# Moving the load of the first half of x out of the batch loop's opening block, into the setup's last block and the tail of the previous batch

A Trainium2 kernel in raw Bass, reviewed for correctness before it was run.

## The reference

~~~python
import numpy as np
import jax
import jax.numpy as jnp
def _softmax(x, axis=-1):
    return jax.nn.softmax(x, axis=axis)
def _gelu(x):
    return jax.nn.gelu(x, approximate=True)
def _silu(x):
    return jax.nn.silu(x)
def _sigmoid(x):
    return jax.nn.sigmoid(x)
def _layernorm(x, axis=-1, eps=1e-05):
    m = jnp.mean(x, axis=axis, keepdims=True)
    v = jnp.var(x, axis=axis, keepdims=True)
    return (x - m) / jnp.sqrt(v + eps)
def _scatter_add(tgt, idx, src, axis=0):
    return tgt.at[idx].add(src)
def _segment_sum(src, seg, n):
    return jax.ops.segment_sum(src, seg, n)
kernel_name = 'mk_pixart_seq_d2_seqx_r4_8fe15a'
def setup_inputs(seed: int=0):
    np.random.seed(seed)
    _w = jnp.asarray
    def _rec_inputs():
        import jax
        import jax.numpy as jnp
        _rk = jax.random.key(seed)
        x = -0.0003929 + 0.9999 * jax.random.normal(jax.random.fold_in(_rk, 1), (4, 1024, 256), jnp.float32)
        _lenS = 1024 - jax.random.randint(jax.random.fold_in(_rk, 7), (4,), 0, max(1, 1024 // 4) + 1, jnp.int32)
        _lenS2 = 77 - jax.random.randint(jax.random.fold_in(_rk, 8), (4,), 0, max(1, 77 // 4) + 1, jnp.int32)
        _ctx_1024P = jax.random.normal(jax.random.fold_in(_rk, 11), (4, 16, 256), jnp.float32)
        _ctx_1024c = jax.random.dirichlet(jax.random.fold_in(_rk, 511), 0.3 * jnp.ones((16,), jnp.float32), (4, 77))
        _ctx_1024t = jnp.einsum('bsk,bkd->bsd', _ctx_1024c, _ctx_1024P)
        _ctx_1024t = _ctx_1024t * jax.lax.rsqrt(jnp.mean(jnp.square(_ctx_1024t)) + 1e-12) * 0.953939
        ctx_1024 = -1.39393e-06 + 0.999914 * (_ctx_1024t + 0.3 * jax.random.normal(jax.random.fold_in(_rk, 611), (4, 77, 256), jnp.float32))
        cond_1024 = -0.00920427 + 1.00102 * jax.random.normal(jax.random.fold_in(_rk, 12), (4, 256), jnp.float32)
        _validS = jnp.arange(1024)[None, :] < _lenS[:, None]
        _validS2 = jnp.arange(77)[None, :] < _lenS2[:, None]
        _causal = jnp.tril(jnp.ones((1024, 1024), dtype=bool))
        mask_BxS2_bf1 = jnp.ones((4, 77), dtype=bool)
        mask_SxS_bk0 = jnp.logical_not(jnp.broadcast_to(_validS[0:1, :], (1024, 1024)))
        return (x, ctx_1024, cond_1024, mask_BxS2_bf1, mask_SxS_bk0)
    x, ctx_1024, cond_1024, mask_BxS2_bf1, mask_SxS_bk0 = _rec_inputs()
    def _L0_xcond_setup():
        import jax, jax.numpy as jnp
        import numpy as np
        EPS = 1e-05
        def _ada_ln(x, c, W_ss, b_ss):
            mu = jnp.mean(x, axis=-1, keepdims=True)
            var = jnp.mean((x - mu) ** 2, axis=-1, keepdims=True)
            h = (x - mu) / jnp.sqrt(var + EPS)
            ss = jax.nn.silu(c) @ W_ss + b_ss
            scale, bias = jnp.split(ss, 2, axis=-1)
            return (1.0 + scale)[:, None, :] * h + bias[:, None, :]
        key = jax.random.key(seed)
        ks = jax.random.split(key, 12)
        B, Lq, Lkv, H = (8, 512, 128, 256)
        s = 0.02
        return {'x_q': jax.random.normal(ks[0], (B, Lq, H), jnp.float32), 'x_kv': jax.random.normal(ks[1], (B, Lkv, H), jnp.float32), 't_vec': jax.random.normal(ks[2], (B, H), jnp.float32), 'Wq': jax.random.normal(ks[3], (H, H), jnp.float32) * s, 'bq': jnp.zeros((H,), jnp.float32), 'Wkv': jax.random.normal(ks[4], (H, 2 * H), jnp.float32) * s, 'bkv': jnp.zeros((2 * H,), jnp.float32), 'Wp': jax.random.normal(ks[5], (H, H), jnp.float32) * s, 'bp': jnp.zeros((H,), jnp.float32), 'Wss_q': jax.random.normal(ks[6], (H, 2 * H), jnp.float32) * s, 'bss_q': jnp.zeros((2 * H,), jnp.float32), 'Wss_kv': jax.random.normal(ks[7], (H, 2 * H), jnp.float32) * s, 'bss_kv': jnp.zeros((2 * H,), jnp.float32)}
    _L0_xcond_all = _L0_xcond_setup()
    _L0_xcond_in = {k: v for k, v in _L0_xcond_all.items() if k in ('Wq', 'bq', 'Wkv', 'bkv', 'Wp', 'bp', 'Wss_q', 'bss_q', 'Wss_kv', 'bss_kv')}
    del _L0_xcond_all
    def _L1_xcond_setup():
        import jax, jax.numpy as jnp
        import numpy as np
        B, N, D, H, LC = (2, 256, 256, 16, 77)
        HD = D // H
        BLOCK = 16
        ROPE_BASE = 10000.0
        EPS = 1e-05
        def _block_diff_mask(n, block_size):
            idx = np.arange(2 * n)
            q = idx[:, None]
            kv = idx[None, :]
            fq = q >= n
            fkv = kv >= n
            bq = np.where(fq, (q - n) // block_size, q // block_size)
            bkv = np.where(fkv, (kv - n) // block_size, kv // block_size)
            block_diagonal = (bq == bkv) & (fq == fkv)
            offset_block_causal = (bq > bkv) & fkv & ~fq
            block_causal = (bq >= bkv) & fq & fkv
            return jnp.asarray(block_diagonal | offset_block_causal | block_causal)
        def _rope_tables(n):
            inv_freq = 1.0 / ROPE_BASE ** (np.arange(0, HD, 2, dtype=np.float32) / HD)
            freqs = np.outer(np.arange(n, dtype=np.float32), inv_freq)
            emb = np.concatenate([freqs, freqs], axis=-1)
            cos = jnp.asarray(np.cos(emb), jnp.float32)[None, :, None, :]
            sin = jnp.asarray(np.sin(emb), jnp.float32)[None, :, None, :]
            return (cos, sin)
        def _ln(x, w):
            xf = x.astype(jnp.float32)
            mu = jnp.mean(xf, axis=-1, keepdims=True)
            var = jnp.mean(jnp.square(xf - mu), axis=-1, keepdims=True)
            y = (xf - mu) * jax.lax.rsqrt(var + EPS)
            return y * w[None, None, :]
        def _apply_rope(t, cos, sin):
            t1, t2 = jnp.split(t, 2, axis=-1)
            rot = jnp.concatenate([-t2, t1], axis=-1)
            return t * cos + rot * sin
        def _attn(q, k, v, mask):
            scale = 1.0 / np.sqrt(HD)
            s = jnp.einsum('bqhd,bkhd->bhqk', q, k) * scale
            s = jnp.where(mask, s, jnp.finfo(s.dtype).min)
            a = jax.nn.softmax(s, axis=-1)
            return jnp.einsum('bhqk,bkhd->bqhd', a, v)
        key = jax.random.key(seed)
        ks = jax.random.split(key, 16)
        w = lambda k, shp: jax.random.normal(k, shp, jnp.float32) * 0.02
        inp = {'x': jax.random.normal(ks[0], (B, 2 * N, D), jnp.float32), 'cond_global': jax.random.normal(ks[1], (B, D), jnp.float32), 'cond_tokens': jax.random.normal(ks[2], (B, LC, D), jnp.float32), 'adaLN_W': w(ks[3], (D, 9 * D)), 'adaLN_b': w(ks[4], (9 * D,)), 'norm1_w': jnp.ones((D,), jnp.float32), 'qkv_W': w(ks[5], (D, 3 * D)), 'attn_out_W': w(ks[6], (D, D)), 'normc_w': jnp.ones((D,), jnp.float32), 'cq_W': w(ks[7], (D, D)), 'ck_W': w(ks[8], (D, D)), 'cv_W': w(ks[9], (D, D)), 'co_W': w(ks[10], (D, D)), 'norm2_w': jnp.ones((D,), jnp.float32), 'mlp_W1': w(ks[11], (D, 4 * D)), 'mlp_b1': w(ks[12], (4 * D,)), 'mlp_W2': w(ks[13], (4 * D, D)), 'mlp_b2': w(ks[14], (D,)), 'cond_kv_mask': jnp.ones((B, LC), bool), 'attn_mask': _block_diff_mask(N, BLOCK)}
        return inp
    _L1_xcond_all = _L1_xcond_setup()
    _L1_xcond_in = {k: v for k, v in _L1_xcond_all.items() if k in ('adaLN_W', 'adaLN_b', 'norm1_w', 'qkv_W', 'attn_out_W', 'normc_w', 'cq_W', 'ck_W', 'cv_W', 'co_W', 'norm2_w', 'mlp_W1', 'mlp_b1', 'mlp_W2', 'mlp_b2')}
    del _L1_xcond_all
    return {'x': x, 'ctx_1024': ctx_1024, 'cond_1024': cond_1024, 'mask_BxS2_bf1': mask_BxS2_bf1, 'mask_SxS_bk0': mask_SxS_bk0, 'L0_xcond_Wq': _L0_xcond_in['Wq'], 'L0_xcond_bq': _L0_xcond_in['bq'], 'L0_xcond_Wkv': _L0_xcond_in['Wkv'], 'L0_xcond_bkv': _L0_xcond_in['bkv'], 'L0_xcond_Wp': _L0_xcond_in['Wp'], 'L0_xcond_bp': _L0_xcond_in['bp'], 'L0_xcond_Wss_q': _L0_xcond_in['Wss_q'], 'L0_xcond_bss_q': _L0_xcond_in['bss_q'], 'L0_xcond_Wss_kv': _L0_xcond_in['Wss_kv'], 'L0_xcond_bss_kv': _L0_xcond_in['bss_kv'], 'L1_xcond_adaLN_W': _L1_xcond_in['adaLN_W'], 'L1_xcond_adaLN_b': _L1_xcond_in['adaLN_b'], 'L1_xcond_norm1_w': _L1_xcond_in['norm1_w'], 'L1_xcond_qkv_W': _L1_xcond_in['qkv_W'], 'L1_xcond_attn_out_W': _L1_xcond_in['attn_out_W'], 'L1_xcond_normc_w': _L1_xcond_in['normc_w'], 'L1_xcond_cq_W': _L1_xcond_in['cq_W'], 'L1_xcond_ck_W': _L1_xcond_in['ck_W'], 'L1_xcond_cv_W': _L1_xcond_in['cv_W'], 'L1_xcond_co_W': _L1_xcond_in['co_W'], 'L1_xcond_norm2_w': _L1_xcond_in['norm2_w'], 'L1_xcond_mlp_W1': _L1_xcond_in['mlp_W1'], 'L1_xcond_mlp_b1': _L1_xcond_in['mlp_b1'], 'L1_xcond_mlp_W2': _L1_xcond_in['mlp_W2'], 'L1_xcond_mlp_b2': _L1_xcond_in['mlp_b2']}
def reference(x, ctx_1024, cond_1024, mask_BxS2_bf1, mask_SxS_bk0, L0_xcond_Wq, L0_xcond_bq, L0_xcond_Wkv, L0_xcond_bkv, L0_xcond_Wp, L0_xcond_bp, L0_xcond_Wss_q, L0_xcond_bss_q, L0_xcond_Wss_kv, L0_xcond_bss_kv, L1_xcond_adaLN_W, L1_xcond_adaLN_b, L1_xcond_norm1_w, L1_xcond_qkv_W, L1_xcond_attn_out_W, L1_xcond_normc_w, L1_xcond_cq_W, L1_xcond_ck_W, L1_xcond_cv_W, L1_xcond_co_W, L1_xcond_norm2_w, L1_xcond_mlp_W1, L1_xcond_mlp_b1, L1_xcond_mlp_W2, L1_xcond_mlp_b2):
    import jax
    import jax.numpy as jnp
    def _L0_xcond_ref(x_q, x_kv, t_vec, Wq, bq, Wkv, bkv, Wp, bp, Wss_q, bss_q, Wss_kv, bss_kv):
        import jax, jax.numpy as jnp
        import numpy as np
        EPS = 1e-05
        def _ada_ln(x, c, W_ss, b_ss):
            mu = jnp.mean(x, axis=-1, keepdims=True)
            var = jnp.mean((x - mu) ** 2, axis=-1, keepdims=True)
            h = (x - mu) / jnp.sqrt(var + EPS)
            ss = jax.nn.silu(c) @ W_ss + b_ss
            scale, bias = jnp.split(ss, 2, axis=-1)
            return (1.0 + scale)[:, None, :] * h + bias[:, None, :]
        B, Lq, H = x_q.shape
        Lkv = x_kv.shape[1]
        nh = 16
        dh = H // nh
        xq = _ada_ln(x_q, t_vec, Wss_q, bss_q)
        xkv = _ada_ln(x_kv, t_vec, Wss_kv, bss_kv)
        q = (xq @ Wq + bq).reshape(B, Lq, nh, dh)
        kv = (xkv @ Wkv + bkv).reshape(B, Lkv, 2, nh, dh)
        k = kv[:, :, 0]
        v = kv[:, :, 1]
        scores = jnp.einsum('bqhd,bkhd->bhqk', q, k) / jnp.sqrt(jnp.float32(dh))
        attn = jax.nn.softmax(scores, axis=-1)
        out = jnp.einsum('bhqk,bkhd->bqhd', attn, v).reshape(B, Lq, H)
        return x_q + (out @ Wp + bp)
    def _L1_xcond_ref(x, cond_global, cond_tokens, adaLN_W, adaLN_b, norm1_w, qkv_W, attn_out_W, normc_w, cq_W, ck_W, cv_W, co_W, norm2_w, mlp_W1, mlp_b1, mlp_W2, mlp_b2, cond_kv_mask, attn_mask):
        import jax, jax.numpy as jnp
        import numpy as np
        B, N, D, H, LC = (2, 256, 256, 16, 77)
        HD = D // H
        BLOCK = 16
        ROPE_BASE = 10000.0
        EPS = 1e-05
        def _block_diff_mask(n, block_size):
            idx = np.arange(2 * n)
            q = idx[:, None]
            kv = idx[None, :]
            fq = q >= n
            fkv = kv >= n
            bq = np.where(fq, (q - n) // block_size, q // block_size)
            bkv = np.where(fkv, (kv - n) // block_size, kv // block_size)
            block_diagonal = (bq == bkv) & (fq == fkv)
            offset_block_causal = (bq > bkv) & fkv & ~fq
            block_causal = (bq >= bkv) & fq & fkv
            return jnp.asarray(block_diagonal | offset_block_causal | block_causal)
        def _rope_tables(n):
            inv_freq = 1.0 / ROPE_BASE ** (np.arange(0, HD, 2, dtype=np.float32) / HD)
            freqs = np.outer(np.arange(n, dtype=np.float32), inv_freq)
            emb = np.concatenate([freqs, freqs], axis=-1)
            cos = jnp.asarray(np.cos(emb), jnp.float32)[None, :, None, :]
            sin = jnp.asarray(np.sin(emb), jnp.float32)[None, :, None, :]
            return (cos, sin)
        def _ln(x, w):
            xf = x.astype(jnp.float32)
            mu = jnp.mean(xf, axis=-1, keepdims=True)
            var = jnp.mean(jnp.square(xf - mu), axis=-1, keepdims=True)
            y = (xf - mu) * jax.lax.rsqrt(var + EPS)
            return y * w[None, None, :]
        def _apply_rope(t, cos, sin):
            t1, t2 = jnp.split(t, 2, axis=-1)
            rot = jnp.concatenate([-t2, t1], axis=-1)
            return t * cos + rot * sin
        def _attn(q, k, v, mask):
            scale = 1.0 / np.sqrt(HD)
            s = jnp.einsum('bqhd,bkhd->bhqk', q, k) * scale
            s = jnp.where(mask, s, jnp.finfo(s.dtype).min)
            a = jax.nn.softmax(s, axis=-1)
            return jnp.einsum('bhqk,bkhd->bqhd', a, v)
        b, s, d = x.shape
        n = s // 2
        mod = (cond_global @ adaLN_W + adaLN_b)[:, None, :]
        sh_msa, sc_msa, g_msa, sh_x, sc_x, g_x, sh_mlp, sc_mlp, g_mlp = jnp.split(mod, 9, axis=-1)
        x_norm = _ln(x, norm1_w) * (1 + sc_msa) + sh_msa
        cos, sin = _rope_tables(n)
        def qkv(h):
            t = (h @ qkv_W).reshape(b, n, 3, H, HD)
            q, k, v = (t[:, :, 0], t[:, :, 1], t[:, :, 2])
            return (_apply_rope(q, cos, sin), _apply_rope(k, cos, sin), v)
        q1, k1, v1 = qkv(x_norm[:, :n])
        q2, k2, v2 = qkv(x_norm[:, n:])
        q = jnp.concatenate([q1, q2], axis=1)
        k = jnp.concatenate([k1, k2], axis=1)
        v = jnp.concatenate([v1, v2], axis=1)
        self_out = _attn(q, k, v, attn_mask[None, None]).reshape(b, s, d) @ attn_out_W
        x = x + g_msa * self_out
        xc = _ln(x, normc_w) * (1 + sc_x) + sh_x
        qc = (xc @ cq_W).reshape(b, s, H, HD)
        kc = (cond_tokens @ ck_W).reshape(b, LC, H, HD)
        vc = (cond_tokens @ cv_W).reshape(b, LC, H, HD)
        cross = _attn(qc, kc, vc, cond_kv_mask[:, None, None, :]).reshape(b, s, d) @ co_W
        x = x + g_x * cross
        xm = _ln(x, norm2_w) * (1 + sc_mlp) + sh_mlp
        h = jax.nn.gelu(xm @ mlp_W1 + mlp_b1, approximate=True)
        mlp_out = h @ mlp_W2 + mlp_b2
        return x + g_mlp * mlp_out
    x = _L0_xcond_ref(x, ctx_1024, cond_1024, L0_xcond_Wq, L0_xcond_bq, L0_xcond_Wkv, L0_xcond_bkv, L0_xcond_Wp, L0_xcond_bp, L0_xcond_Wss_q, L0_xcond_bss_q, L0_xcond_Wss_kv, L0_xcond_bss_kv)
    x = _L1_xcond_ref(x, cond_1024, ctx_1024, L1_xcond_adaLN_W, L1_xcond_adaLN_b, L1_xcond_norm1_w, L1_xcond_qkv_W, L1_xcond_attn_out_W, L1_xcond_normc_w, L1_xcond_cq_W, L1_xcond_ck_W, L1_xcond_cv_W, L1_xcond_co_W, L1_xcond_norm2_w, L1_xcond_mlp_W1, L1_xcond_mlp_b1, L1_xcond_mlp_W2, L1_xcond_mlp_b2, mask_BxS2_bf1, mask_SxS_bk0)
    return x
_drawn_inputs = setup_inputs
def setup_inputs(seed=0):
    import zlib
    import numpy as np
    out = dict(_drawn_inputs(seed))
    spreads = {'L0_xcond_bq': (0.0, 2.0),
     'L0_xcond_bkv': (0.0, 0.1),
     'L0_xcond_bp': (0.0, 0.1),
     'L0_xcond_bss_q': (0.0, 0.8),
     'L0_xcond_bss_kv': (0.0, 0.649),
     'L1_xcond_norm1_w': (1.0, 0.6),
     'L1_xcond_normc_w': (1.0, 0.6),
     'L1_xcond_norm2_w': (1.0, 0.6)}
    factors = {'L0_xcond_Wq': 8.0,
     'L0_xcond_Wss_q': 8.0,
     'L1_xcond_adaLN_b': 8.0,
     'L1_xcond_qkv_W': 3.203,
     'L1_xcond_attn_out_W': 3.174,
     'L1_xcond_cq_W': 8.0,
     'L1_xcond_ck_W': 8.0,
     'L1_xcond_cv_W': 3.406,
     'L1_xcond_co_W': 3.347,
     'L1_xcond_mlp_b1': 26.587,
     'L1_xcond_mlp_b2': 8.0}
    for name, (base, spread) in spreads.items():
        noise = np.random.default_rng([zlib.crc32(name.encode()), seed]).standard_normal(out[name].shape)
        drawn = base * np.exp(spread * noise) if base else spread * noise
        out[name] = jnp.asarray(drawn.astype(out[name].dtype))
    for name, factor in factors.items():
        out[name] = (out[name] * factor).astype(out[name].dtype)
    return out
~~~

## The kernel before

This version passed the check below.

Parts that the change does not touch are left out, as marked.

~~~python
from contextlib import ExitStack
import concourse.bass as bass
from concourse import mybir
F32 = mybir.dt.float32
BF16 = mybir.dt.bfloat16
U8 = mybir.dt.uint8
I32 = mybir.dt.int32
ALU = mybir.AluOpType
ACT = mybir.ActivationFunctionType
AX_X = mybir.AxisListType.X
P = 128
B, S, D = 4, 1024, 256
C = D // P
T = S // P
HALF = 512
NH, HD = 16, 16
LC = 77
FF = 4 * D
EPS = 1e-5
SCALE = HD ** -0.5
MASKED = -1e30
N_SLOT = 6
Q_SLOTS = (0, 0, 1, 0, 2, 1)
K_SLOTS = (0, 1, 0, 2, 0, 1)
BIAS_ROW = N_SLOT * HD
MAX_ROWS = BIAS_ROW + 1
STACK = MAX_ROWS + 3
CONST_COLS = dict(ident=(0, P), cos=(P, S // 2), sin=(P + S // 2, S // 2),
                  before=(P + S, T), iota=(P + S + T, T), tile=(P + S + 2 * T, 1))
CONST_N = P + S + 2 * T + 1
VEC_ROWS = {}
# ... lines 32 to 36 left out
N_VEC = _at
N_MOD = 26
NORMS = dict(q0=(0, 2), kv0=(4, 6), n1=(10, 8), nc=(16, 14), n2=(22, 20))
GATES = dict(msa=12, x=18, mlp=24)
# ... lines 41 to 47 left out
class Signal:
    def __init__(self, sem):
        self.sem, self.at = sem, 0
    def reserve(self, n):
        start = self.at
        self.at += n
        return start
def build(nc, a, out):
    ctx = ExitStack()
    with ctx:
        def sb(name, shape, dt=F32):
            return ctx.enter_context(nc.sbuf_tensor(name, shape, dt))
# ... lines 60 to 117 left out
        k_ctx_dram = nc.dram_tensor("k_ctx_stacks", (STACK, NH, B * 2 * P), BF16, kind="Internal").ap()
        ps = ctx.enter_context(nc.psum_tensor("ps", [P, 8, HALF], F32))
        signals = []
        def signal(name):
            s = Signal(ctx.enter_context(nc.semaphore(name)))
# ... lines 123 to 125 left out
        late_loads = signal("late_loads")
        x_loaded = [signal("x_loaded_0"), signal("x_loaded_1")]
        stored = signal("stored")
        k_stacked = signal("k_stacked")
        q_stacked = [signal("q_stacked_0"), signal("q_stacked_1")]
# ... lines 131 to 182 left out
        def context_norm(x_tiles, n_tiles, norm_scale, norm_shift, dst, n_groups, group_cols):
            per_group = n_tiles // n_groups
            st0, va0, rs0 = stats_ready.reserve(2), var_ready.reserve(1), rstd_ready.reserve(1)
            xh0, xt0 = xhat_ready.reserve(n_tiles), xT_transposed.reserve(2 * n_groups)
            xa0, xd0 = xT_ready.reserve(n_groups), xT_dve.reserve(n_groups)
            with nc.Block() as block:
                @block.vector
# ... lines 190 to 240 left out
        def norm(half, i, x_wait):
            st0, va0, rs0 = stats_ready.reserve(2), var_ready.reserve(1), rstd_ready.reserve(1)
            xh0, xt0, xr0 = xhat_ready.reserve(4), xT_transposed.reserve(1), xT_ready.reserve(2)
            tiles = range(4 * half, 4 * half + 4)
            four = slice(4 * half, 4 * half + 4)
# ... lines 246 to 273 left out
            def act(act):
                act.wait_ge(xT_transposed.sem, xt0 + 1)
                for c in range(C):
                    nc.scalar.activation(xT[:, c, half * HALF:(half + 1) * HALF], ps[:, 2 * half + c, :],
                                         ACT.Identity, bias=affine_b[:, i, 1, c:c + 1],
                                         scale=affine_b[:, i, 0, c:c + 1]).then_inc(xT_ready.sem, 1)
            return Stage(dve=dve, pool=pool, pe=pe, act=act, done=xr0 + 2, xhat_done=xh0 + 4,
                         transposed=xt0 + 1)
        def add_bias(half, after, row):
            bi0 = biased.reserve(1)
            def pool(pool):
                pool.wait_ge(xhat_ready.sem, after.xhat_done)
# ... lines 286 to 289 left out
        def parts_of(half, rest, parts, source):
            hi0, re0, mi0 = (s.reserve(C) for s in (high_ready, rest_ready, middle_ready))
            low = k_low_ready if parts is k_parts else low_ready
            lo0 = low.reserve(C)
            cols = slice(half * HALF, (half + 1) * HALF)
            def act_high(act, wait):
                for m in range(C):
# ... lines 297 to 328 left out
        def stack_q(sp, half, parts):
            cols = slice(half * HALF, (half + 1) * HALF)
            for part, ready in enumerate(parts.ready):
                sp.wait_ge(*ready)
# ... lines 333 to 336 left out
        def query(half, w, bias, after):
            pr0 = product.reserve(C)
            sk0 = q_stacked[half].reserve(16 * N_SLOT * C)
            parts = parts_of(half, q_rest, q_parts, lambda m: (ps[:, 4 + 2 * half + m, :], bias(m)))
            def pe(pe):
                pe.wait_ge(xT_ready.sem, after.done)
                for m in range(C):
                    for c in range(C):
                        last = nc.tensor.matmul(ps[:, 4 + 2 * half + m, :], w[:, c, m * P:(m + 1) * P],
                                                xT[:, c, half * HALF:(half + 1) * HALF],
                                                start=(c == 0), stop=(c == C - 1))
                    last.then_inc(product.sem, 1)
# ... lines 349 to 352 left out
        def scores_max(half, k_of, keys, mask_tile, running, free):
            n = 8
            sc0, mt0 = scores_ready.reserve(n), max_taken.reserve(n)
            view = ps[:].rearrange("p (u b) (h k) -> p u (b h) k", u=4, h=4)
            dst = tile_max if running else neg_max
# ... lines 358 to 380 left out
        def turn_max(half, taken):
            tu0, hi0 = max_turned.reserve(1), max_high.reserve(1)
            re0, mi0, lo0 = max_rest1.reserve(1), max_middle.reserve(1), max_low.reserve(1)
            sk0 = q_stacked[half].reserve(48)
            rows = NH * T // 2
            bank = ps[0:rows, 4 + 2 * half, 0:P]
# ... lines 387 to 413 left out
        def weigh(half, k_of, v, mask_tile, add_to, q_ready, free):
            ke0, ex0, pv0 = keyed_ready.reserve(NH // 2), exp_done.reserve(NH // 2), pv_done.reserve(4)
            rd0, no0 = recip_done.reserve(2 * C if add_to == "last" else C), normed.reserve(C)
            or0 = o_read.reserve(C if add_to == "last" else 0)
            read, read0 = (o_read, or0) if add_to == "last" else (normed, no0)
            cols = slice(half * HALF, (half + 1) * HALF)
            def pe(pe):
                def products(quad):
# ... lines 422 to 469 left out
                        dve.wait_ge(recip_done.sem, rd0 + 2 * g + 1)
                        nc.vector.reciprocal(sums[:, g, cols], sums[:, g, cols]).then_inc(recip_done.sem, 1)
                        dve.wait_ge(o_read.sem, or0 + g + 1)
                        dve.wait_ge(recip_done.sem, rd0 + 2 * g + 2)
                        nc.vector.tensor_tensor(xT[:, g, cols], xT[:, g, cols], sums[:, g, cols], ALU.mult)\
                            .then_inc(normed.sem, 1)
                    elif add_to:
                        nc.vector.tensor_tensor(sums[:, g, cols], sums[:, g, cols], total, ALU.add)\
                            .then_inc(recip_done.sem, 1)
                        nc.vector.tensor_tensor(xT[:, g, cols], xT[:, g, cols], o, ALU.add)\
                            .then_inc(normed.sem, 1)
                    else:
                        nc.vector.reciprocal(inverse[:, g, :], total).then_inc(recip_done.sem, 1)
                        dve.wait_ge(recip_done.sem, rd0 + g + 1)
                        nc.vector.tensor_tensor(xT[:, g, cols], o, inverse[:, g, :], ALU.mult)\
                            .then_inc(normed.sem, 1)
            return Stage(pe=pe, act=act, dve=dve, done=no0 + C)
        def project_back(half, act_in, weights, n_chunks, wait_input, wait_bias):
            pr0, xr0 = out_product.reserve(2), x_ready.reserve(2)
            def pe(pe):
                wait_input(pe)
                for k in range(2):
                    for r in range(2):
                        for c in range(n_chunks):
                            last = nc.tensor.matmul(ps[:, 2 * half + k, r * D:(r + 1) * D], act_in(c, 2 * k + r),
                                                    weights[:, c, :], start=(c == 0), stop=(c == n_chunks - 1))
                    last.then_inc(out_product.sem, 1)
            def dve(dve):
                if wait_bias is not None:
                    dve.wait_ge(biased.sem, wait_bias)
                for k in range(2):
                    dve.wait_ge(out_product.sem, pr0 + k + 1)
                    two = x[:, 4 * half + 2 * k:4 * half + 2 * k + 2, :].rearrange("p t d -> p (t d)")
                    nc.vector.tensor_tensor(two, two, ps[:, 2 * half + k, :], ALU.add).then_inc(x_ready.sem, 1)
            return Stage(pe=pe, dve=dve, done=xr0 + 2)
        def xT_tile(half):
            return lambda c, k: xT[:, c, half * HALF + k * P:half * HALF + (k + 1) * P]
        ada_w = arena_a[:, 0:C * 18 * P].rearrange("p (c n) -> p c n", c=C)
        ss_q = arena_a[:, 4608:5632].rearrange("p (c n) -> p c n", c=C)
        ss_kv = arena_a[:, 5632:6656].rearrange("p (c n) -> p c n", c=C)
        w_kv = arena_r[:, 0:1024].rearrange("p (c n) -> p c n", c=C)
        w_ck = arena_r[:, 1024:1536].rearrange("p (c n) -> p c n", c=C)
        w_cv = arena_r[:, 1536:2048].rearrange("p (c n) -> p c n", c=C)
        cT_norm = arena_r[:, 2048:3072].rearrange("p (c n) -> p c n", c=C)
        cT_raw = arena_r[:, 3072:4096].rearrange("p (c n) -> p c n", c=C)
        kc = arena_r[:, 4096:6144].rearrange("p (c b l k) -> p c b l k", c=C, b=B, l=2)
        kc_flat = arena_r[:, 4096:6144].rearrange("p (c n) -> p c n", c=C)
        kc_parts = k_parts
        mask_raw = arena_r[:, 6144:8192].bitcast(U8).rearrange("p (t k) -> p t k", t=T)
        k_ctx_all = arena_a[:, :].bitcast(BF16).rearrange("p (h k) -> p h k", h=NH)
        ctx_tok = x[:, 0:B, :]
        temps = arena_r[:, 8192:10240].rearrange("p (c s) -> p c s", c=C)
        vec_rows = temps[0:N_VEC, 0, 0:P]
        cond = temps[0:B, 0, 128:128 + D]
        ctx_mask = temps[:, 1, 0:B * LC // 4].bitcast(U8).rearrange("p (b k) -> p b k", b=B)
        condT = temps[:, 0, 512:512 + C * B].rearrange("p (c b) -> p c b", c=C)
        siluT = temps[:, 0, 544:544 + C * B].rearrange("p (c b) -> p c b", c=C)
        expT = temps[:, 0, 576:576 + C * B].rearrange("p (c b) -> p c b", c=C)
        mod = temps[:, 0, 640:640 + N_MOD * B].rearrange("p (j b) -> p j b", j=N_MOD)
        bv_row = temps[:, 0, 768:768 + D]
        any_ctx = temps[:, 1, 128:128 + B]
        key_bias = temps[:, 1, 256:768].bitcast(BF16).rearrange("p (b l k) -> p b l k", b=B, l=2)
        any_q = temps[:, 1, 800:800 + T]
        none_q = temps[:, 1, 816:816 + T]
        keep = temps[:, 1, 832:832 + T]
        seen = temps[:, 1, 848:848 + T * T].rearrange("p (t k) -> p t k", t=T)
        list_tmp = temps[:, 1, 920:920 + 24]
        bias_nat = xT[:].rearrange("p c s -> p (c s)").bitcast(BF16).rearrange("p (t k) -> p t k", t=4)
        with nc.Block() as block:
            @block.sync
            def _(sp):
                def load(dst, src, signal=loads):
                    sp.dma_start(dst[:], src).then_inc(signal.sem, 16)
                    signal.at += 16
                load(const[:], a["shape_consts"])
# ... lines 545 to 767 left out
                pe.wait_ge(dve_done.sem, 22)
                nc.tensor.matmul(ps[0:T, 1, 0:1], constant("before")[0:T, :], list_tmp[0:T, 1:2], start=True, stop=True)\
                    .then_inc(pe_done.sem, 1)
                pe.wait_ge(dve_done.sem, 24)
                nc.tensor.matmul(ps[0:1, 2, 0:1], constant("iota")[0:T, 1:2], list_tmp[0:T, 1:2], start=True, stop=True)
                nc.tensor.matmul(ps[0:1, 2, 1:1 + T], constant("tile")[0:T, :], list_tmp[0:T, 8:8 + T], start=True,
                                 stop=True).then_inc(pe_done.sem, 1)
            dve_done.at, pe_done.at = 25, 10
        for q4 in range(2):
            with nc.Block() as block:
                d0, p0 = dve_done.reserve(3), pe_done.reserve(8)
                @block.vector
                def _(dve):
                    for t in range(4):
                        tt = 4 * q4 + t
                        last = nc.vector.tensor_scalar(bias_nat[:, t, :], mask_raw[:, tt, :], 1.0, none_q[:, tt:tt + 1],
                                                       ALU.subtract, ALU.mult)
                    last.then_inc(dve_done.sem, 1)
                    for j in range(T):
                        dve.wait_ge(pe_done.sem, p0 + j + 1)
                        last = nc.vector.tensor_copy(mask_bias[:, j, q4 * HALF:(q4 + 1) * HALF],
                                                     ps[:, j % 8, :].bitcast(BF16)[:, 0:HALF])
                @block.tensor
                def _(pe):
                    pe.wait_ge(dve_done.sem, d0 + 1)
                    for j in range(T):
                        for t in range(4):
                            last = nc.tensor.transpose(ps[:, j % 8, :].bitcast(BF16)[:, t * P:(t + 1) * P],
                                                       bias_nat[:, t, j * P:(j + 1) * P], ident_bf[:])
                        last.then_inc(pe_done.sem, 1)
                dve_done.at = d0 + 1
        with nc.Block() as block:
            d0, p0, a0 = dve_done.at, pe_done.at, act_done.at
            @block.sync
            def _(sp):
                sp.wait_ge(k_stacked.sem, k_stacked.at)
                sp.dma_start(k_ctx_dram, k_ctx_all[0:STACK]).then_inc(stored.sem, 16)
                sp.wait_ge(stored.sem, 16)
            @block.scalar
            def _(act):
                for t in range(T):
                    if t >= 2:
                        act.wait_ge(pe_done.sem, p0 + t - 1)
                    nc.scalar.activation(spread[:, t % 2, :], any_q[:, t:t + 1].to_broadcast([P, P]), ACT.Copy)\
                        .then_inc(act_done.sem, 1)
            @block.tensor
            def _(pe):
                for t in range(T):
                    pe.wait_ge(act_done.sem, a0 + t + 1)
                    nc.tensor.matmul(ps[:, t // 4, (t % 4) * P:(t % 4 + 1) * P], spread[:, t % 2, :], ident, start=True,
                                     stop=True).then_inc(pe_done.sem, 1)
            @block.vector
            def _(dve):
                dve.wait_ge(pe_done.sem, p0 + T)
                for half in range(2):
                    for k, table in enumerate((cos_k, sin_k)):
                        nc.vector.tensor_tensor(rope_q[:, k, half * HALF:(half + 1) * HALF], ps[:, half, :], table,
                                                ALU.mult)
        clear_signals()
        first_tile = nc.values_load(tile_list[0:1, 1:2], min_val=0, max_val=T - 1)
        n_tiles = nc.values_load(tile_list[0:1, 0:1], min_val=1, max_val=T)
        with nc.Fori(0, B) as b:
            def gate_weights():
                gs0, gr0, ga0 = gate_spread.reserve(8), gate_rows.reserve(4), gated.reserve(4)
                def act(act):
                    for i in range(4):
                        for c in range(C):
                            if i >= 1:
                                act.wait_ge(gate_rows.sem, gr0 + i)
                            nc.scalar.activation(spread[:, c, :], gates_b[:, i, c:c + 1].to_broadcast([P, P]),
                                                 ACT.Copy).then_inc(gate_spread.sem, 1)
                def pe(pe):
                    for i in range(4):
                        for c in range(C):
                            pe.wait_ge(gate_spread.sem, gs0 + C * i + c + 1)
                            at = c * P
# ... lines 844 to 856 left out
                return Stage(act=act, pe=pe, dve=dve, done=ga0 + 4)
            def finish(weighs, outs, norms):
                def pe(pe):
                    weighs[0].pe(pe)
# ... lines 861 to 863 left out
                def dve(dve):
                    weighs[0].dve(dve)
                    weighs[1].dve(dve)
                    outs[0].dve(dve)
                    norms[0].dve(dve)
                    outs[1].dve(dve)
                    norms[1].dve(dve)
                return Stage(pe=pe, dve=dve)
            def cross_attention(layer, norms, w_query, bias, weights, row, extra, next_norm):
                rows = [add_bias(u, norms[u], row) for u in range(2)] if row is not None else [None, None]
                queries = [query(u, w_query, bias, norms[u]) for u in range(2)]
                def k_of(h, rows, n):
                    return k_ctx[0:rows, h, layer * P:layer * P + n]
# ... lines 877 to 898 left out
                def pe(pe):
                    norms[0].pe(pe)
                    queries[0].pe(pe)
                    norms[1].pe(pe)
                    queries[1].pe(pe)
                    if extra is not None:
# ... lines 905 to 912 left out
                def act(act):
                    norms[0].act(act)
                    queries[0].act_high(act)
                    norms[1].act(act)
                    queries[0].act_middle(act)
                    queries[1].act_high(act)
# ... lines 919 to 960 left out
            def key_stack(h, rows):
                return k_self[0:rows, h, :]
            def self_inputs(norms):
                ro0, ra0, mo0 = rope_step.reserve(8), rope_added.reserve(8), moved.reserve(4)
                pr0 = product.reserve(12)
                k_sets = [parts_of(u, k_rest, k_parts, None) for u in range(2)]
                q_sets = [parts_of(u, q_rest, q_parts, None) for u in range(2)]
                def chunks(pe, u, at):
                    for m in range(C):
                        for c in range(C):
                            last = nc.tensor.matmul(ps[:, 4 + 2 * u + m, :], w_qkv[:, c, at + m * P:at + (m + 1) * P],
                                                    xT[:, c, u * HALF:(u + 1) * HALF],
                                                    start=(c == 0), stop=(c == C - 1))
                        last.then_inc(product.sem, 1)
# ... lines 975 to 983 left out
                def pe(pe):
                    norms[0].pe(pe)
                    pe.wait_ge(xT_ready.sem, norms[0].done)
                    chunks(pe, 0, D)
                    values(pe, 0)
                    norms[1].pe(pe)
                    pe.wait_ge(xT_ready.sem, norms[1].done)
                    chunks(pe, 1, D)
                    pe.wait_ge(rope_step.sem, ro0 + 2)
# ... lines 993 to 996 left out
                def rope(dve, n):
                    is_q, u, m = n // 4, n // 2 % 2, n % 2
                    cols = slice(u * HALF, (u + 1) * HALF)
                    dst = (q_rest if is_q else k_rest)[:, m, cols]
                    cos, sin = (rope_q[:, 0, cols], rope_q[:, 1, cols]) if is_q else (cos_k, sin_k)
# ... lines 1002 to 1009 left out
                def rope_add(pool, n):
                    is_q, u, m = n // 4, n // 2 % 2, n % 2
                    dst = (q_rest if is_q else k_rest)[:, m, u * HALF:(u + 1) * HALF]
                    pool.wait_ge(rope_step.sem, ro0 + n + 1)
                    nc.gpsimd.tensor_tensor(dst, dst, turned[:, m, :], ALU.subtract if m == 0 else ALU.add)\
# ... lines 1015 to 1042 left out
                    pool.wait_ge(product.sem, pr0 + 12)
                    nc.gpsimd.memset(xT[:], 0.0)
                def move_v(act, u):
                    for k in (2 * u, 2 * u + 1):
                        act.wait_ge(product.sem, pr0 + v_at[u] + k % 2 + 1)
                        nc.scalar.activation(v_self[:, 2 * k:2 * k + 2, :].rearrange("p t d -> p (t d)"),
                                             ps[:, k, :], ACT.Copy).then_inc(moved.sem, 1)
                def act(act):
                    norms[0].act(act)
                    move_v(act, 0)
                    norms[1].act(act)
                    k_sets[0].act_high(act, turned_wait(0))
                    k_sets[1].act_high(act, turned_wait(2))
                    k_sets[0].act_middle(act)
                    q_sets[0].act_high(act, turned_wait(4))
                    k_sets[1].act_middle(act)
                    move_v(act, 1)
                    q_sets[0].act_middle(act)
                    q_sets[1].act_high(act, turned_wait(6))
                    q_sets[1].act_middle(act)
                def sp(sp):
                    stack_key_tile(sp, first_tile, k_sets)
                    for u in range(2):
                        stack_q(sp, u, q_sets[u])
                def free_max(u):
                    def wait(pe):
                        pe.wait_ge(k_stacked.sem, 16 * N_SLOT * C)
                        pe.wait_ge(q_stacked[u].sem, stacks_at[u])
                        if u == 0:
                            pe.wait_ge(moved.sem, mo0 + 4)
                    return wait
                stacks_at = [q_stacked[u].reserve(16 * N_SLOT * C) + 16 * N_SLOT * C for u in range(2)]
                maxes = [scores_max(u, key_stack, P, biases(first_tile), False, free_max(u)) for u in range(2)]
                return Stage(pe=pe, act=act, dve=dve, pool=pool, sp=sp), maxes
            with nc.Block() as block:
                gates_of = gate_weights()
                norms = [norm(u, 0, None) for u in range(2)]
                for u in range(2):
                    x_loaded[u].reserve(16)
                loads.reserve(32)
                first, after = cross_attention(0, norms, w_q, lambda m: vcol("bq", m), w_p, bp_row,
                                                     gates_of, 2)
                inputs, first_max = self_inputs(after)
                turns = [turn_max(u, first_max[u].done) for u in range(2)]
                @block.tensor
                def _(pe):
                    first.pe(pe)
                    inputs.pe(pe)
                    first_max[0].pe(pe, 0, 8)
                    first_max[1].pe(pe, 0, 4)
                    turns[0].pe(pe)
                    first_max[1].pe(pe, 4, 8)
                    turns[1].pe(pe)
                @block.scalar
                def _(act):
                    first.act(act)
                    inputs.act(act)
                    turns[0].act(act)
                    turns[1].act(act)
                @block.vector
                def _(dve):
                    nc.vector.tensor_copy(affine_b[:].rearrange("p n k c -> p (n k c)"),
                                          affine[:, bass.ds(b, 1)].rearrange("p o n k c -> p (o n k c)"))
                    nc.vector.tensor_copy(gates_b[:].rearrange("p n c -> p (n c)"),
                                          gates[:, bass.ds(b, 1)].rearrange("p o n c -> p (o n c)"))
                    for u in range(2):
                        dve.wait_ge(x_loaded[u].sem, 16)
                        norms[u].dve(dve)
                    first.dve(dve)
                    inputs.dve(dve)
                    first_max[0].dve(dve, 0, 8)
                    first_max[1].dve(dve, 0, 4)
                    turns[0].dve(dve)
                    first_max[1].dve(dve, 4, 8)
                    turns[1].dve(dve)
                @block.gpsimd
                def _(pool):
                    pad_v(nc.gpsimd, 0, v_ctx[:, bass.ds(b, 1), 0, :].rearrange("p o d -> p (o d)"))
                    norms[0].pool(pool)
                    norms[1].pool(pool)
                    first.pool(pool)
                    inputs.pool(pool)
                    turns[0].pool(pool)
                    turns[1].pool(pool)
                @block.sync
                def _(sp):
                    for u in range(2):
                        sp.dma_start(x[:, 4 * u:4 * u + 4, :],
                                     a["x"][b, u * HALF:(u + 1) * HALF, :].rearrange("(t p) d -> p t d", p=P))\
                            .then_inc(x_loaded[u].sem, 16)
                    sp.dma_start(q_stack[BIAS_ROW:BIAS_ROW + 1].rearrange("o u h s -> o (u h s)"), ones_row[:])\
                        .then_inc(loads.sem, 16)
                    sp.dma_start(k_ctx[0:STACK], k_ctx_dram[:, :, bass.ds(b * (2 * P), 2 * P)]).then_inc(loads.sem, 16)
                    first.sp(sp)
                    inputs.sp(sp)
                    for u in range(2):
                        turns[u].sp(sp)
                    for u in range(2):
                        sp.wait_ge(q_stacked[u].sem, turns[u].done)
            clear_signals()
            with nc.If(n_tiles > 1):
                with nc.Fori(1, n_tiles) as i:
                    j = nc.values_load(tile_list[0:1, bass.ds(i + 1, 1)], min_val=0, max_val=T - 1)
                    with nc.Block() as block:
                        maxes = [scores_max(u, key_stack, P, biases(j), True,
                                            lambda pe: pe.wait_ge(k_stacked.sem, 16 * N_SLOT * C)) for u in range(2)]
                        @block.sync
                        def _(sp):
                            stack_key_tile(sp, j)
                        @block.tensor
                        def _(pe):
                            maxes[0].pe(pe, 0, 8)
                            maxes[1].pe(pe, 0, 8)
                        @block.vector
                        def _(dve):
                            for u in range(2):
                                maxes[u].dve(dve, 0, 8)
                                dve.wait_ge(max_taken.sem, maxes[u].done)
                                nc.vector.tensor_tensor(neg_max[:, u], neg_max[:, u], tile_max[:, u], ALU.min)
                    clear_signals()
                with nc.Block() as block:
                    turns = [turn_max(u, None) for u in range(2)]
                    @block.tensor
                    def _(pe):
                        turns[0].pe(pe)
                        turns[1].pe(pe)
                    @block.scalar
# ... lines 1170 to 1187 left out
                with nc.Fori(1, n_tiles) as i:
                    j = nc.values_load(tile_list[0:1, bass.ds(i + 1, 1)], min_val=0, max_val=T - 1)
                    with nc.Block() as block:
                        pa0 = pool_done.reserve(1)
                        weighs = [weigh(u, key_stack, v_pad[:, 1], biases(j), True, None, lambda pe, g: None)
                                  for u in range(2)]
# ... lines 1194 to 1224 left out
            with nc.Block() as block:
# ... lines 1226 to 1231 left out
                self_end = finish(weighs, self_out, after)
                second, norms = cross_attention(1, after, w_cq, lambda m: 0.0,
                                                      w_gated[:, C:2 * C], None, None, 4)
                rows = [add_bias(u, norms[u], gb2_row) for u in range(2)]
                F = FF // P
                pr0, mo0 = product.reserve(2 * F), moved.reserve(2 * F)
                mlp_out = [project_back(u, lambda c, k, u=u: hidden[:, u, c, k * P:(k + 1) * P],
                                        w_gated[:, 2 * C:2 * C + F], F,
# ... lines 1240 to 1242 left out
                def _(pe):
                    self_end.pe(pe)
                    second.pe(pe)
                    norms[0].pe(pe)
                    for n in range(2 * F):
                        u, f = n // F, n % F
                        if n == F - 2:
                            norms[1].pe(pe)
                        if f == 0:
                            pe.wait_ge(xT_ready.sem, norms[u].done)
                        if n >= 4:
                            pe.wait_ge(moved.sem, mo0 + n - 3)
                        for c in range(C):
                            last = nc.tensor.matmul(ps[:, 4 + n % 4, :], w_1[:, c, f * P:(f + 1) * P],
                                                    xT[:, c, u * HALF:(u + 1) * HALF],
                                                    start=(c == 0), stop=(c == C - 1))
                        last.then_inc(product.sem, 1)
                    mlp_out[0].pe(pe)
                    mlp_out[1].pe(pe)
                @block.scalar
                def _(act):
                    weighs[0].act(act)
                    weighs[1].act(act)
                    second.act(act)
                    norms[0].act(act)
                    for n in range(2 * F):
                        if n == F - 2:
                            norms[1].act(act)
                        act.wait_ge(product.sem, pr0 + n + 1)
                        nc.scalar.activation(hidden[:, n // F, n % F, :], ps[:, 4 + n % 4, :], ACT.Gelu_apprx_tanh,
                                             bias=vcol("mlp_b1", n % F)).then_inc(moved.sem, 1)
                @block.vector
                def _(dve):
                    self_end.dve(dve)
                    second.dve(dve)
                    mlp_out[0].dve(dve)
                    mlp_out[1].dve(dve)
                @block.gpsimd
                def _(pool):
                    pad_v(nc.gpsimd, 0, v_ctx[:, bass.ds(b, 1), 1, :].rearrange("p o d -> p (o d)"))
                    after[0].pool(pool)
                    after[1].pool(pool)
                    second.pool(pool)
                    rows[0].pool(pool)
                    rows[1].pool(pool)
                @block.sync
                def _(sp):
                    second.sp(sp)
                    for u in range(2):
                        sp.wait_ge(x_ready.sem, mlp_out[u].done)
                        sp.dma_start(out[b, u * HALF:(u + 1) * HALF, :].rearrange("(t p) d -> p t d", p=P),
                                     x[:, 4 * u:4 * u + 4, :]).then_inc(stored.sem, 16)
                    sp.wait_ge(stored.sem, 32)
            clear_signals()
_NAMES = {
    "x": "x", "ctx": "ctx_1024", "cond": "cond_1024", "ctx_mask": "mask_BxS2_bf1", "mask": "mask_SxS_bk0",
    "Wq": "L0_xcond_Wq", "bq": "L0_xcond_bq", "Wkv": "L0_xcond_Wkv", "bkv": "L0_xcond_bkv", "Wp": "L0_xcond_Wp",
    "bp": "L0_xcond_bp", "Wss_q": "L0_xcond_Wss_q", "bss_q": "L0_xcond_bss_q", "Wss_kv": "L0_xcond_Wss_kv",
    "bss_kv": "L0_xcond_bss_kv", "adaLN_W": "L1_xcond_adaLN_W", "adaLN_b": "L1_xcond_adaLN_b",
    "norm1_w": "L1_xcond_norm1_w", "qkv_W": "L1_xcond_qkv_W", "attn_out_W": "L1_xcond_attn_out_W",
    "normc_w": "L1_xcond_normc_w", "cq_W": "L1_xcond_cq_W", "ck_W": "L1_xcond_ck_W", "cv_W": "L1_xcond_cv_W",
    "co_W": "L1_xcond_co_W", "norm2_w": "L1_xcond_norm2_w", "mlp_W1": "L1_xcond_mlp_W1",
    "mlp_b1": "L1_xcond_mlp_b1", "mlp_W2": "L1_xcond_mlp_W2", "mlp_b2": "L1_xcond_mlp_b2",
}
def by_component(v):
    import numpy as np
    return np.ascontiguousarray(v.reshape(-1, NH, HD).swapaxes(1, 2)).reshape(v.shape)
def shape_consts():
    import numpy as np
    t = np.zeros((P, CONST_N), np.float32)
    def put(name, v):
        at, n = CONST_COLS[name]
        t[:v.shape[0], at:at + n] = v
    put("ident", np.eye(P, dtype=np.float32))
    inv_freq = 1.0 / 10000.0 ** (np.arange(0, HD, 2, dtype=np.float32) / HD)
    angle = np.outer(np.arange(S // 2, dtype=np.float32), inv_freq).T
    component = np.arange(P) // NH
    put("cos", np.cos(angle)[component].astype(np.float32))
    put("sin", np.sin(angle)[component].astype(np.float32))
    i = np.arange(T)
    put("before", (i[:, None] < i[None, :]).astype(np.float32))
    put("iota", np.tile(i.astype(np.float32), (T, 1)))
    put("tile", i[:, None].astype(np.float32))
    return t
def kernel(**inputs):
    import numpy as np
    import concourse.bacc as bacc
    from concourse.bass_utils import run_bass_kernel_spmd
    nc = bacc.Bacc("TRN2", target_bir_lowering=False, num_devices=1, dynamic_dma_scratch_size=1024)
    arrays, aps = {}, {}
# ... lines 1333 to 1338 left out
    for short, v in given.items():
        arrays[f"in_{short}"] = v
        aps[short] = nc.dram_tensor(f"in_{short}", v.shape, mybir.dt.from_np(v.dtype), kind="ExternalInput").ap()
    out = nc.dram_tensor("out_0", (B, S, D), F32, kind="ExternalOutput").ap()
# ... lines 1343 to 1346 left out
~~~

## The change

The first block of each batch used to begin by loading both halves of x from DRAM. The change loads half 0 of batch 0 during the last setup block. It loads half 0 of every later batch at the end of the previous batch, as soon as that half's output store has finished reading the buffer. The load then overlaps the second half's MLP tail and store, so the first normalisation can start at once. Half 1 is still loaded inside the batch's own opening block.

~~~diff
--- before.py
+++ after.py
@@ -503,8 +503,12 @@
                     nc.vector.tensor_tensor(two, two, ps[:, 2 * half + k, :], ALU.add).then_inc(x_ready.sem, 1)
             return Stage(pe=pe, dve=dve, done=xr0 + 2)
         def xT_tile(half):
             return lambda c, k: xT[:, c, half * HALF + k * P:half * HALF + (k + 1) * P]
+        def load_x(sp, batch, half):
+            sp.dma_start(x[:, 4 * half:4 * half + 4, :],
+                         a["x"][batch, half * HALF:(half + 1) * HALF, :].rearrange("(t p) d -> p t d", p=P))\
+                .then_inc(x_loaded[half].sem, 16)
         ada_w = arena_a[:, 0:C * 18 * P].rearrange("p (c n) -> p c n", c=C)
         ss_q = arena_a[:, 4608:5632].rearrange("p (c n) -> p c n", c=C)
         ss_kv = arena_a[:, 5632:6656].rearrange("p (c n) -> p c n", c=C)
         w_kv = arena_r[:, 0:1024].rearrange("p (c n) -> p c n", c=C)
@@ -801,9 +805,11 @@
             @block.sync
             def _(sp):
                 sp.wait_ge(k_stacked.sem, k_stacked.at)
                 sp.dma_start(k_ctx_dram, k_ctx_all[0:STACK]).then_inc(stored.sem, 16)
+                load_x(sp, 0, 0)
                 sp.wait_ge(stored.sem, 16)
+                sp.wait_ge(x_loaded[0].sem, 16)
             @block.scalar
             def _(act):
                 for t in range(T):
                     if t >= 2:
@@ -1076,10 +1082,9 @@
                 return Stage(pe=pe, act=act, dve=dve, pool=pool, sp=sp), maxes
             with nc.Block() as block:
                 gates_of = gate_weights()
                 norms = [norm(u, 0, None) for u in range(2)]
-                for u in range(2):
-                    x_loaded[u].reserve(16)
+                x_loaded[1].reserve(16)
                 loads.reserve(32)
                 first, after = cross_attention(0, norms, w_q, lambda m: vcol("bq", m), w_p, bp_row,
                                                      gates_of, 2)
                 inputs, first_max = self_inputs(after)
@@ -1104,11 +1109,11 @@
                     nc.vector.tensor_copy(affine_b[:].rearrange("p n k c -> p (n k c)"),
                                           affine[:, bass.ds(b, 1)].rearrange("p o n k c -> p (o n k c)"))
                     nc.vector.tensor_copy(gates_b[:].rearrange("p n c -> p (n c)"),
                                           gates[:, bass.ds(b, 1)].rearrange("p o n c -> p (o n c)"))
-                    for u in range(2):
-                        dve.wait_ge(x_loaded[u].sem, 16)
-                        norms[u].dve(dve)
+                    norms[0].dve(dve)
+                    dve.wait_ge(x_loaded[1].sem, 16)
+                    norms[1].dve(dve)
                     first.dve(dve)
                     inputs.dve(dve)
                     first_max[0].dve(dve, 0, 8)
                     first_max[1].dve(dve, 0, 4)
@@ -1125,12 +1130,9 @@
                     turns[0].pool(pool)
                     turns[1].pool(pool)
                 @block.sync
                 def _(sp):
-                    for u in range(2):
-                        sp.dma_start(x[:, 4 * u:4 * u + 4, :],
-                                     a["x"][b, u * HALF:(u + 1) * HALF, :].rearrange("(t p) d -> p t d", p=P))\
-                            .then_inc(x_loaded[u].sem, 16)
+                    load_x(sp, b, 1)
                     sp.dma_start(q_stack[BIAS_ROW:BIAS_ROW + 1].rearrange("o u h s -> o (u h s)"), ones_row[:])\
                         .then_inc(loads.sem, 16)
                     sp.dma_start(k_ctx[0:STACK], k_ctx_dram[:, :, bass.ds(b * (2 * P), 2 * P)]).then_inc(loads.sem, 16)
                     first.sp(sp)
@@ -1291,9 +1293,12 @@
                     for u in range(2):
                         sp.wait_ge(x_ready.sem, mlp_out[u].done)
                         sp.dma_start(out[b, u * HALF:(u + 1) * HALF, :].rearrange("(t p) d -> p t d", p=P),
                                      x[:, 4 * u:4 * u + 4, :]).then_inc(stored.sem, 16)
-                    sp.wait_ge(stored.sem, 32)
+                        sp.wait_ge(stored.sem, 16 * (u + 1))
+                        if u == 0:
+                            load_x(sp, (b + 1) % B, 0)
+                    sp.wait_ge(x_loaded[0].sem, 16)
             clear_signals()
 _NAMES = {
     "x": "x", "ctx": "ctx_1024", "cond": "cond_1024", "ctx_mask": "mask_BxS2_bf1", "mask": "mask_SxS_bk0",
     "Wq": "L0_xcond_Wq", "bq": "L0_xcond_bq", "Wkv": "L0_xcond_Wkv", "bkv": "L0_xcond_bkv", "Wp": "L0_xcond_Wp",
~~~

## The check

The check is the build for the chip, then a run in the instruction-level simulator with its race detector on. The run must end, and the outputs must be finite and agree with the reference within bounds. The ways it can end:

A. it passes
B. a data race: two accesses to the same memory (SBUF, PSUM or DRAM) that nothing orders, a PSUM bank conflict among them
C. a semaphore race: a wait that different increments can meet, or an increment or clear that is not ordered with a wait and can change what the wait sees
D. deadlock or hang: instructions wait on each other for ever, whether the build finds the cycle, the simulator stops, or the run times out
E. NaN or inf turns up in an output or on the way
F. wrong values: finite, but they differ from the reference by more than the check allows
G. a read of memory that was never written or still holds another tile's data, or an access out of bounds
H. the build refuses the kernel: no space, an operand or instruction that the hardware rules do not allow, or a check of the builder such as low-precision accumulation
I. the chip stops the program with an error

## The review, before the run

**Reuse of x[:, 0:4, :] in the closing block.** The last compute writer is `mlp_out[0].dve`. It waits on `biased` for the pool's `rows[0]` add, and that add itself waits on `xhat_ready`. SP waits for `x_ready` to reach `mlp_out[0].done` and then starts the store. `sp.wait_ge(stored.sem, 16 * (u + 1))` holds SP until 16, and only then is `load_x(sp, (b + 1) % B, 0)` issued. So the pool's reads, the DVE's writes and the store's read all precede the load. What still runs afterwards (`mlp_out[1]`, the second store) touches tiles 4 to 7 only: `project_back` indexes `4 * half + 2 * k`, and `norm` and `add_bias` are also per half. Safe.

**Reuse in setup.** `ctx_tok = x[:, 0:B, :]` with B = 4 is exactly the region loaded early. Its visible use belongs to the context norm, in earlier blocks. The shown part of the last setup block uses `spread`, `any_q`, `ps`, `rope_q` and `k_ctx_all` (arena_a), and the block before it uses `bias_nat` (xT). None overlaps x. The setup already relies on block ends for ordering.

**The removed wait.** `norms[0].dve` no longer waits on `x_loaded[0]`. Both producers end with `sp.wait_ge(x_loaded[0].sem, 16)`, followed by the block end and `clear_signals()`. DMA, SP wait, block end, DVE is therefore a complete chain. Half 1 keeps `dve.wait_ge(x_loaded[1].sem, 16)`.

**Counts on `stored`.**
- Setup adds 16 and waits for 16.
- Each closing block waits for 16 before the second store is issued, then for 32. No two stores are in flight on this semaphore, which is stricter than before.

**Counts on `x_loaded[0]`.**
- Setup goes from 0 to 16 and is cleared.
- The opening block adds nothing.
- The closing block goes from 0 to 16, waits and is cleared, on each of the four trips.

**The clear.** `x_loaded[0].at` is never advanced now, since `reserve(16)` is kept only for index 1. This would matter if the hidden `clear_signals` cleared only signals with a non-zero `at`. The count would then start batch 0 at 16, the closing wait would pass at once, and the next batch would race with the load.

The earlier, passing version argues against that. Its setup block raises `stored` by 16 with no `reserve` in the visible code of that block. A leftover 16 would have let `wait_ge(stored.sem, 32)` pass with one store still in flight. An unconditional clear is the reading that fits.

**Index.** `(b + 1) % B` gives 1, 2, 3, 0, all within bounds. The last trip reloads batch 0 needlessly, but waits for it, so nothing is left in flight. It needs the runtime loop value to accept `%` and to lower it for a DRAM index. The visible code only shows `+` and `*` on such values (`i + 1`, `b * (2 * P)`), so a small build risk remains.

**Deadlock.** SP issues the load without waiting on anything new that depends on a later SP step. `second.sp` comes first, as before. The x and `stored` waits depend only on DMA completion and on DVE work that does not wait for SP's tail. No cycle.

**Layout and numerics.** `load_x` uses the same source slice, rearrange and destination as the removed code. dtypes are unchanged, x is fully written before use, and no arithmetic changes. PSUM is not touched.

The place that deserves the least trust is the pair of `(b + 1) % B` and the uncounted `x_loaded[0]`, because both rest on code that is not shown.

Chances: A 86%, B 4%, C 3%, D 1%, E 0.5%, F 1%, G 0.5%, H 3.5%, I 0.5%.

Forecast: A.

## The result

The version passed the check.

## Which parts matter

Each of these was run through the same check:

- the change without its part at lines 1108 to 1110 (from `for u in range(2):`) of the kernel before: deadlocked ("DeadlockException: Deadlock detected! / simulate(): machine quiescent with 76 timeline(s) still parked — deadlock: /   core 0 I-1592: parked on SemWait { wait: SyncWait { sync_type: semaphore, id: 116, ant_name: Some("xT_transposed"), wait_mode: sem_ge_imm, wait_value: Some(1), wait_reg: None }, receive_overhead_ns: 8 }")
- the change without its part at lines 1295 to 1295 (from `sp.wait_ge(stored.sem, 32)`) of the kernel before: gave wrong values ("output 0 (4, 1024, 256): relative error 9.482e-01 (under 2e-2 is asked for); farthest at (3, 79, 186): 5.542674541473389 for -4.319686412811279")

## Why

The change splits one load into three places, so five things have to hold.

**The buffer is free when the early load is issued.** In the closing block SP waits for `x_ready` to reach `mlp_out[0].done` and issues the store of half 0. It then runs `sp.wait_ge(stored.sem, 16 * (u + 1))`, which is 16 for u = 0, and only after that `load_x(sp, (b + 1) % B, 0)`. The last compute write to `x[:, 0:4, :]` is `mlp_out[0].dve`, which comes before the store. The shown accesses to x that may run beside the load, `mlp_out[1]` and the second store, use tiles 4 to 7.

**The 16 is unambiguous.** The second store is issued only on the next pass of the loop, so 16 can come from the first store alone. A small slip would be to issue both stores first and then wait for 16. The Trainium skill ("DMA: Bandwidth & Descriptors") says that DMAs sharing a semaphore can fill its count between them before the earlier one has fully landed. The wait for 16 would then not show that the first store is complete (not run). Issuing the load before the wait would also depart from that page's advice, which says that placing both on one queue is no substitute for waiting on the first DMA's semaphore (not run).

**The data has landed before it is used.** The opening block no longer waits on `x_loaded[0]`. The setup's last block and the closing block therefore end with `sp.wait_ge(x_loaded[0].sem, 16)`, ahead of the block end and `clear_signals()`. Dropping the setup's wait would let `norms[0].dve` start before the load is complete, and would leave an increment unordered with the clear (not run).

**The count starts from zero.** `x_loaded[0].at` is never advanced in the shown code now, so the count depends on `clear_signals()` resetting the semaphore anyway.
- The first run with a part left out decides this. It kept the old loop with `dve.wait_ge(x_loaded[u].sem, 16)` and deadlocked.
- In code order, that DVE wait on `x_loaded[0]` stands before `norms[0].dve`. Nothing in the opening block increments `x_loaded[0]`, since SP loads only half 1 there.
- Had the 16 from the setup's load survived, the wait would have passed. The count was therefore cleared.
- The tool names a wait for `xT_transposed` to reach 1. This matches `act.wait_ge(xT_transposed.sem, xt0 + 1)` in `norm`, which lies downstream of the stalled normalisation. The DVE wait is the holder by deduction; the printed message does not list it.

Removing the consumer's wait was therefore not a simplification. It was required once the clear sits between the load and its use.

**Each batch gets its own rows.** In the second run the closing block kept `sp.wait_ge(stored.sem, 32)` and issued no load. The opening block loads only half 1, so for b = 1, 2 and 3 half 0 still held the previous batch's final x. The run ended with finite wrong values, farthest at (3, 79, 186): batch 3, row 79, inside half 0 (rows 0 to 511). No wait was left that could expose the missing load. The pass also shows that the builder accepts `(b + 1) % B`. Without `% B` the last trip would address batch 4 of 4 (not run).

**Not settled.** The early load in setup was never left out. By the code, without the load and its wait batch 0 would normalise what setup left in `x[:, 0:4, :]`, where `ctx_tok` lies; without the load alone, SP would wait for ever on `x_loaded[0]` (not run). The rows reloaded by the last trip are never used, so the outputs cannot show which batch they came from. No times are given, so any gain in speed is open.

## On a chip

The pass does not show how the early load, the second store and the MLP tail overlap in real time, nor whether the load is hidden. For the moved load, the order on the chip rests on the full-count waits and the block ends in the code together with the DMA skill page, which says that only the full 16 means all data has landed. No chip run is shown.

## The review in hindsight

The review was right. Its deciding step was the count on `x_loaded[0]`. It saw that `at` is never advanced, worked out what a surviving 16 would do, and used the uncounted `stored` semaphore of the passing version to conclude that "An unconditional clear is the reading that fits." The run that kept the old DVE wait bears this out: it deadlocked, which it could not have done with the 16 still standing.

The ordering of store, wait and load in the closing block was also traced correctly, including that no two stores share `stored` in flight. The small build risk given to `(b + 1) % B` is closed by the pass. The review did not spell out that keeping the old wait would hang, but its counts ("The opening block adds nothing") imply it.

## What to carry to other kernels

When a load is hoisted across a semaphore clear, move its wait to the producer's side of the clear, check that something (here the block end) orders the consumer after that wait, and delete the consumer's old wait. A wait left behind counts from zero and hangs if nothing raises the semaphore after the clear, as in one run here. When a buffer is prefetched for the next trip, check that every trip's refill is issued, because a missing one can leave finite old data and no error until the values are compared. Before refilling a buffer that a store reads, the safe course is to wait for that store's full count on a semaphore that no other DMA in flight is raising, or for the total of all the DMAs in flight on it.
